# A change to a kernel

A Trainium2 kernel in raw Bass. Each change is traced through the code before it is run; then its result is given, and at the end why.

## The inputs

From the reference program:

~~~python
kernel_name = 'mk_flamingo_gated_d1_seqx_r4_f06d11'
~~~

The reference program's inputs, by name, type and shape:

~~~text
x: float32 [128, 128, 256]
ctx_768: float32 [128, 128, 192]
mask_BxS2_bf1: bool [128, 128]
g_xattn: float32 [1]
g_ffn: float32 [1]
L0_xattn_Wq: float32 [256, 256]
L0_xattn_Wk: float32 [192, 256]
L0_xattn_Wv: float32 [192, 256]
L0_xattn_Wo: float32 [256, 256]
L0_ffn_W1: float32 [1024, 256]
L0_ffn_b1: float32 [1024]
L0_ffn_W2: float32 [256, 1024]
L0_ffn_b2: float32 [256]
~~~

## The kernel

This version passes the check below. Parts that the changes do not touch are left out, as marked.

~~~python
from contextlib import ExitStack
import concourse.bass as bass
from concourse import mybir
F32 = mybir.dt.float32
F16 = mybir.dt.float16
BF16 = mybir.dt.bfloat16
I32 = mybir.dt.int32
U8 = mybir.dt.uint8
ACT = mybir.ActivationFunctionType
ALU = mybir.AluOpType
AX = mybir.AxisListType
HEADS = 16
EPS = 1e-5
NEWTON = 3
LN_B = 7
RSQRT_SEED = float(0x5F3759DF)
LN_PARTS = 5 + 3 * NEWTON
class Group:
    def __init__(self, half, parity):
        self.half, self.parity = half, parity
    def after(self, k):
        s = self.parity + k
        return Group(self.half + s // 2, s % 2)
    @property
    def n(self):
        return self.half * 2 + self.parity
    def batch(self, b):
        return self.half * 4 + (2 * self.parity + b)
def bass_gated_cross_attention_ternary_ffn(
    nc: bass.Bass, x, ctx_in, mask, g_xattn, g_ffn, wq, wk, wv, wo, w1, b1, w2, b2, out
):
    B, S, D = x.shape
    C = ctx_in.shape[2]
    FF = w1.shape[0]
    P = 128
    HD = D // HEADS
    KD = D // P
    C1 = C - P
    T = 2 * S
    NG = B // 2
    UH = 4
    UNITS = HEADS // UH
    VC = 2 * HD + 1
    FB = FF // P
    QB = 4
    NQ = B // QB
    SCALE = float(HD) ** -0.5
    HR = 3 * HD
    SR = HR + 2
    MAX_UNIT = 64.0
    LAG = 2
    HBUF = 4
    assert S == P and D == KD * P and 0 < C1 <= P and UH * S == 512 and B % 8 == 0 and FB % HBUF == 0
    x_v = x.rearrange("b s d -> s b d")
    out_v = out.rearrange("b s d -> s b d")
    ctx_v = ctx_in.rearrange("b s c -> s b c")
    with ExitStack() as top:
        def sem(name):
            return top.enter_context(nc.semaphore(name))
        def sb(name, shape, dt, where=top):
            return where.enter_context(nc.sbuf_tensor(name, shape, dt))
        xres = sb("xres", [P, B, D], F32)
        ident = sb("ident", [P, P], F32)
        ident16 = sb("ident16", [P, P], F16)
        ones = sb("ones", [P, P], F32)
        gates = sb("gates", [P, 4], F32)
        stats = sb("stats", [P, QB, 6], F32)
        meanvar = sb("meanvar", [P, QB, 2], F32)
        rstd = sb("rstd", [P, 4, QB], F32)
        gate_x, gate_f = gates[:, 2:3], gates[:, 3:4]
        one = ExitStack()
        wq_sb = sb("wq_sb", [P, KD, D], F32, one)
        wk_sb = sb("wk_sb", [P, 2, D], F32, one)
        wv_sb = sb("wv_sb", [P, 2, D], F32, one)
        wo_sb = sb("wo_sb", [P, KD, D], F32, one)
        vmask = sb("vmask", [P, B], F32, one)
        escale = sb("escale", [P, B], F32, one)
        masks = [sb(f"masks{p}", [P, 4], F32, one) for p in range(2)]
        ctx_sb = [sb(f"ctx_sb{p}", [P, 2, C], F32, one) for p in range(2)]
        xln = sb("xln", [P, 2, D], F32, one)
        xlnT = sb("xlnT", [P, KD, T], F32, one)
        ctxT = [sb(f"ctxT{p}", [P, 2, T], F32, one) for p in range(2)]
        q16 = [sb(f"q16_{p}", [P, 2, 2, KD, S], F16, one) for p in range(2)]
        k16 = sb("k16", [P, 2, 2, KD, S], F16, one)
        q_rows = [sb(f"q_rows{p}", [SR, 2, HEADS, S], F16, one) for p in range(2)]
        k_rows = [sb(f"k_rows{p}", [64, 2, HEADS, S], F16, one) for p in range(2)]
        v16 = [sb(f"v16_{p}", [P, 2, HEADS, VC], F16, one) for p in range(2)]
        prob = [sb(f"prob{p}", [P, UH * S], F32, one) for p in range(UNITS)]
        probl = [sb(f"probl{p}", [P, UH * S], F16, one) for p in range(UNITS)]
        wq_raw = prob[0][:].rearrange("p (k n) -> p k n", k=KD)
        wk_raw = prob[1][:].rearrange("p (k n) -> p k n", k=2)
        smax = sb("smax", [P, 2, HEADS], F32, one)
        smax16 = sb("smax16", [P, 2, 2 * HEADS], F16, one)
        smaxT = [sb(f"smaxT{p}", [2 * HEADS, S], F16, one) for p in range(2)]
        rsum = sb("rsum", [P, 2, HEADS], F32, one)
        attn = [sb(f"attn{p}", [P, HEADS, HD], F32, one) for p in range(2)]
        attnT = sb("attnT", [P, KD, S], F32, one)
        maskT = attnT[:, 0, :]
        one.close()
        two = ExitStack()
        w1T = sb("w1T", [P, KD, FF], F16, two)
        w2T = sb("w2T", [P, FB, D], F16, two)
        w1_raw = sb("w1_raw", [P, FB, D], F32, two)
        w2_raw = sb("w2_raw", [P, KD, FF], F32, two)
        w_neg = sb("w_neg", [P, FB * D], F16, two)
        w1_t = sb("w1_t", [P, FB, D], F16, two)
        w2_t = sb("w2_t", [P, KD, FF], F16, two)
        wstat = sb("wstat", [P, 8], F32, two)
        b1_sb = sb("b1_sb", [P, FB], F32, two)
        b2_sb = sb("b2_sb", [P, D], F32, two)
        b2g = sb("b2g", [P, D], F32, two)
        yln = sb("yln", [P, QB, D], F32, two)
        y16 = [sb(f"y16_{p}", [P, 2, KD, QB * S], F16, two) for p in range(2)]
        hid = [sb(f"hid{p}", [P, QB * S], F32, two) for p in range(HBUF)]
        hidl = [sb(f"hidl{p}", [P, QB * S], F16, two) for p in range(HBUF)]
        ystage = [sb(f"ystage{p}", [P, QB, D], F32, two) for p in range(2)]
        two.close()
        bank = [top.enter_context(nc.psum_tensor(f"bank{i}", [P, 512], F32)) for i in range(8)]
# ... lines 119 to 142 left out
        v_made, v_high, v_split = sem("v_made"), sem("v_high"), sem("v_split")
# ... lines 144 to 165 left out
        NC_SETS = 5
        def move_parts(sp, g, b, parts, src, dst, moved):
            for i, part in enumerate(parts):
                sp.dma_start(dst[g.parity][i * HD:(i + 1) * HD, b], src[:, part, b]).then_inc(moved[b], 16)
        def move_heads(sp, g, b, split, free):
            if free is not None:
                sp.wait_ge(scored, free)
            sp.wait_ge(q_split, split)
            move_parts(sp, g, b, (0, 1, 0), q16[g.parity], q_rows, q_moved)
            sp.wait_ge(k_split, split)
            move_parts(sp, g, b, (0, 0, 1), k16, k_rows, k_moved)
        def move_max(sp, g, b, copied):
            sp.wait_ge(maxT_copied, copied)
            sp.dma_start(q_rows[g.parity][HR:SR, b], smaxT[b][:]).then_inc(max_moved[b], 16)
        def load_x(sp, g):
            sp.dma_start(xres[:, bass.ds(g.batch(0), 2), :], x_v[:, bass.ds(g.batch(0), 2), :]).then_inc(
                x_in[g.parity], 16)
        def load_ctx(sp, g):
            sp.dma_start(ctx_sb[g.parity][:], ctx_v[:, bass.ds(g.batch(0), 2), :]).then_inc(
                ctx_loaded[g.parity], 16)
        def sp_group(sp, g, left):
            first = isinstance(g.half, int) and g.n == 0
            def held(value):
                return value if isinstance(value, int) else sp.snap(value)
            split1, split2 = held(g.n + 2), held(g.n + 3)
            scored_before = None if first else held(2 * UNITS * g.n)
            scored_b0 = held(2 * UNITS * g.n + UNITS)
            max_b1, max_b0 = held(g.batch(1) + 1), held(g.batch(0) + 3)
            x_past = held(2 * (g.n + 3))
            if left >= 4:
                sp.wait_ge(ln_done, x_past)
                load_x(sp, g.after(4))
            if left >= 3:
                sp.wait_ge(ctx_transposed, split1)
                load_ctx(sp, g.after(3))
            if left >= 1:
                move_heads(sp, g.after(1), 1, split1, scored_before)
            move_max(sp, g, 1, max_b1)
            if left >= 2:
                move_heads(sp, g.after(2), 0, split2, scored_b0)
            if left >= 1:
                move_max(sp, g.after(1), 0, max_b0)
        def transpose_x(pe, g, tr_free):
            for busy in tr_free:
                pe.wait_ge(*busy)
            pe.wait_ge(ln_done, 2 * (g.n + 1))
            for k in range(KD):
                for b in range(2):
                    last = pe.transpose(tr_bank[:, k * T + b * S:k * T + (b + 1) * S],
                                        xln[:, b, k * P:(k + 1) * P], ident[:])
            last.then_inc(x_transposed, 1)
            return [(xT_copied, g.n + 1)]
        def transpose_ctx(pe, g, tr_free):
            for busy in tr_free:
                pe.wait_ge(*busy)
            pe.wait_ge(ctx_loaded[g.parity], 16 * (g.half + 1))
            for b in range(2):
                pe.transpose(tr_bank[:, b * S:(b + 1) * S], ctx_sb[g.parity][:, b, 0:P], ident[:])
            for b in range(2):
                last = pe.transpose(tr_bank[0:C1, T + b * S:T + (b + 1) * S],
                                    ctx_sb[g.parity][:, b, P:C], ident[:])
            last.then_inc(ctx_transposed, 1)
            return [(ctxT_copied, g.n + 1)]
        def project_q(pe, g, m):
            if m == 0:
                pe.wait_ge(xT_copied, g.n + 1)
            for k in range(KD):
                last = pe.matmul(pj_bank[:, m * T:(m + 1) * T], wq_sb[:, k, m * P:(m + 1) * P],
                                 xlnT[:, k, :], start=(k == 0), stop=(k == KD - 1))
            if m == KD - 1:
                last.then_inc(q_made, 1)
        def project_k(pe, g, m):
            if m == 0:
                pe.wait_ge(ctxT_copied, g.n + 1)
            for k, rows in enumerate((P, C1)):
                last = pe.matmul(pj_bank[:, m * T:(m + 1) * T], wk_sb[0:rows, k, m * P:(m + 1) * P],
                                 ctxT[g.parity][0:rows, k, :], start=(k == 0), stop=(k == 1))
            if m == KD - 1:
                last.then_inc(k_made, 1)
        def project_v(pe, g, b):
            for k, rows in enumerate((P, C1)):
                last = pe.matmul(pj_bank[:, b * D:(b + 1) * D], ctxT[g.parity][0:rows, k, b * S:(b + 1) * S],
                                 wv_sb[0:rows, k, :], start=(k == 0), stop=(k == 1))
            if b == 1:
                last.then_inc(v_made, 1)
        def rough_scores(pe, g, b, u):
            n = g.batch(b) * UNITS + u
            if not (isinstance(n, int) and n < 2):
                pe.wait_ge(max_taken, n - 1)
            if u == 0:
                pe.wait_ge(k_moved[b], 16 * 3 * (g.n + 1))
                pe.wait_ge(q_moved[b], 16 * 3 * (g.n + 1))
            for c in range(UH):
                last = pe.matmul(sm_bank[u % 2][:, c * S:(c + 1) * S],
                                 q_rows[g.parity][0:HD, b, u * UH + c, :],
                                 k_rows[g.parity][0:HD, b, u * UH + c, :], start=True, stop=True)
            last.then_inc(rough_scored, 1)
        def transpose_max(pe, g, b, tr_free):
            for busy in tr_free:
                pe.wait_ge(*busy)
            n = g.batch(b)
            pe.wait_ge(max_split, n + 1)
            pe.transpose(tr_bank[0:2 * HEADS, 0:S // 2].bitcast(F16), smax16[:, b, :],
                         ident16[:]).then_inc(max_transposed, 1)
            return [(maxT_copied, n + 1)]
        def scores(pe, g, b, u):
            n = g.batch(b) * UNITS + u
            if u == 0:
                pe.wait_ge(max_moved[b], 16 * (g.n + 1))
            if not (isinstance(n, int) and n < 2):
                pe.wait_ge(exp_done, n - 1)
            for c in range(UH):
                last = pe.matmul(st_bank[u % 2][:, c * S:(c + 1) * S],
                                 k_rows[g.parity][0:SR, b, u * UH + c, :],
                                 q_rows[g.parity][0:SR, b, u * UH + c, :], start=True, stop=True)
            last.then_inc(scored, 1)
        def weigh(pe, g, b, u):
            n = g.batch(b)
            half, c0 = u // 2, u % 2 * UH
            pe.wait_ge(prob_split, n * UNITS + (u + 1))
            if b == 0 and u == 0:
                pe.wait_ge(v_masked, g.n + 1)
                pe.wait_ge(v_split, g.n + 1)
            if u % 2 == 0 and not (isinstance(n, int) and n == 0):
                pe.wait_ge(norm_read, n * 2 + (half - 1))
            for c in range(UH):
                o = pv_bank[half][:, (c0 + c) * VC:(c0 + c + 1) * VC]
                v = v16[g.parity][:, b, u * UH + c, :]
                high = prob[u][:].bitcast(BF16)[:, 2 * c * S + 1:2 * (c + 1) * S:2]
                pe.matmul(o, high, v, start=True, stop=False)
                last = pe.matmul(o, probl[u][:, c * S:(c + 1) * S], v, start=False, stop=True)
            last.then_inc(weighed, 1)
        def transpose_attn(pe, n, b, tr_free):
            for busy in tr_free:
                pe.wait_ge(*busy)
            pe.wait_ge(norm_done, 2 * n + 2)
            for k in range(KD):
                last = pe.transpose(tr_bank[:, k * S:(k + 1) * S],
                                    attn[b][:].rearrange("p h d -> p (h d)")[:, k * P:(k + 1) * P], ident[:])
            last.then_inc(attn_transposed, 1)
            return [(attnT_copied, n + 1)]
        def project_out(pe, n, tr_free):
            for busy in tr_free:
                pe.wait_ge(*busy)
            pe.wait_ge(attnT_copied, n + 1)
            for k in range(KD):
                last = pe.matmul(tr_bank[:, 0:D], attnT[:, k, :], wo_sb[:, k, :], start=(k == 0),
                                 stop=(k == KD - 1))
            last.then_inc(projected, 1)
            return [(x1_done, n + 1)]
        def pe_first(pe):
            pe.wait_ge(consts_set, NC_SETS)
            pe.wait_ge(mask_f32, 1)
            pe.transpose(st_bank[0][:, 0:B], maskT, ident[:]).then_inc(mask_transposed, 1)
            pe.wait_ge(mask_copied, 1)
            pe.matmul(st_bank[1][:, 0:B], ones[:], vmask[:], start=True, stop=True).then_inc(mask_counted, 1)
            g0, g1 = Group(0, 0), Group(0, 1)
            pe.wait_ge(ln_done, 2)
            tr = transpose_x(pe, g0, [])
            pe.wait_ge(weights_in, 16 * 6)
            pe.wait_ge(weights_permuted, 4)
            for m in range(KD):
                project_q(pe, g0, m)
            tr = transpose_ctx(pe, g0, tr)
            pe.wait_ge(q_split, 1)
            for m in range(KD):
                project_k(pe, g0, m)
            pe.wait_ge(k_split, 1)
            for b in range(2):
                project_v(pe, g0, b)
            tr = transpose_ctx(pe, g1, tr)
            pe.wait_ge(v_split, 1)
            for m in range(KD):
                project_k(pe, g1, m)
            tr = transpose_x(pe, g1, tr)
            pe.wait_ge(k_split, 2)
            for m in range(KD):
                project_q(pe, g1, m)
            tr = transpose_x(pe, g0.after(2), tr)
            for u in range(UNITS):
                rough_scores(pe, g0, 0, u)
            transpose_max(pe, g0, 0, tr)
            for u in range(2):
                rough_scores(pe, g0, 1, u)
        def pe_group(pe, g, left):
            first = isinstance(g.half, int) and g.n == 0
            before, g1, g2 = g.after(-1), g.after(1), g.after(2)
            tr = [(maxT_copied, 1)] if first else []
            rough_scores(pe, g, 1, 2)
            scores(pe, g, 0, 0)
            if not first:
                weigh(pe, before, 1, 2)
                tr = project_out(pe, g.batch(0) - 2, tr)
            rough_scores(pe, g, 1, 3)
            scores(pe, g, 0, 1)
            if not first:
                weigh(pe, before, 1, 3)
            if left >= 2:
                tr = transpose_ctx(pe, g2, tr)
                pe.wait_ge(v_split, g.n + 1)
                project_q(pe, g2, 0)
                project_q(pe, g2, 1)
            if left >= 1:
                rough_scores(pe, g1, 0, 0)
            scores(pe, g, 0, 2)
            weigh(pe, g, 0, 0)
            tr = transpose_max(pe, g, 1, tr)
            if left >= 1:
                rough_scores(pe, g1, 0, 1)
            scores(pe, g, 0, 3)
            weigh(pe, g, 0, 1)
            if not first:
                tr = transpose_attn(pe, g.batch(0) - 1, 1, tr)
            if left >= 2:
                pe.wait_ge(q_split, g.n + 3)
                project_k(pe, g2, 0)
                project_k(pe, g2, 1)
            if left >= 1:
                rough_scores(pe, g1, 0, 2)
            scores(pe, g, 1, 0)
            weigh(pe, g, 0, 2)
            if left >= 3:
                tr = transpose_x(pe, g.after(3), tr)
            if left >= 1:
                rough_scores(pe, g1, 0, 3)
            scores(pe, g, 1, 1)
            weigh(pe, g, 0, 3)
            if not first:
                tr = project_out(pe, g.batch(0) - 1, tr)
            if left >= 1:
                rough_scores(pe, g1, 1, 0)
            scores(pe, g, 1, 2)
            weigh(pe, g, 1, 0)
            if left >= 1:
                tr = transpose_max(pe, g1, 0, tr)
                if left >= 2:
                    pe.wait_ge(k_split, g.n + 3)
                else:
                    pe.wait_ge(v_split, g.n + 1)
                project_v(pe, g1, 0)
            if left >= 1:
                rough_scores(pe, g1, 1, 1)
            scores(pe, g, 1, 3)
            weigh(pe, g, 1, 1)
            tr = transpose_attn(pe, g.batch(0), 0, tr)
            if left >= 1:
                project_v(pe, g1, 1)
            if left == 0:
                tr = project_out(pe, g.batch(0), tr)
                for u in range(2, UNITS):
                    weigh(pe, g, 1, u)
                tr = transpose_attn(pe, g.batch(1), 1, tr)
                project_out(pe, g.batch(1), tr)
        def apply_x(act, g):
            act.wait_ge(ln_ready, g.n + 1)
            if not (isinstance(g.half, int) and g.n == 0):
                act.wait_ge(x_transposed, g.n)
            for b in range(2):
                act.activation(xln[:, b, :], row_of(g.batch(b)), ACT.Identity, bias=rstd[:, 3, b:b + 1],
                               scale=rstd[:, 1, b:b + 1]).then_inc(ln_done, 1)
        def copy_xT(act, g):
            act.wait_ge(x_transposed, g.n + 1)
            if not (isinstance(g.half, int) and g.n == 0):
                act.wait_ge(q_made, g.n)
            act.copy(xlnT[:].rearrange("p k t -> p (k t)"), tr_bank[:]).then_inc(xT_copied, 1)
        def copy_ctxT(act, g):
            act.wait_ge(ctx_transposed, g.n + 1)
            if not (isinstance(g.half, int) and g.n < 2):
                act.wait_ge(v_made, g.n - 1)
            act.copy(ctxT[g.parity][:, 0, :], tr_bank[:, 0:T])
            act.copy(ctxT[g.parity][0:C1, 1, :], tr_bank[0:C1, T:2 * T]).then_inc(ctxT_copied, 1)
        def by_batch(psum):
            return psum[:].rearrange("p (m b s) -> p b m s", m=KD, b=2)
        def high_q(act, g):
            act.wait_ge(q_made, g.n + 1)
            if not (isinstance(g.half, int) and g.n < 2):
                for b in range(2):
                    act.wait_ge(q_moved[b], 16 * 3 * (g.n - 1))
            act.copy(q16[g.parity][:, 0], by_batch(pj_bank)).then_inc(q_high, 1)
        def high_k(act, g):
            act.wait_ge(k_made, g.n + 1)
            if not (isinstance(g.half, int) and g.n == 0):
                for b in range(2):
                    act.wait_ge(k_moved[b], 16 * 3 * g.n)
            act.copy(k16[:, 0], by_batch(pj_bank)).then_inc(k_high, 1)
        def high_v(act, g):
            act.wait_ge(v_made, g.n + 1)
            if not (isinstance(g.half, int) and g.n < 2):
                act.wait_ge(weighed, 2 * UNITS * (g.n - 1))
            act.wait_ge(masks_picked, g.n + 1)
            for b in range(2):
                last = act.activation(v16[g.parity][:, b, :, 0:HD],
                                      pj_bank[:, b * D:(b + 1) * D].rearrange("p (h d) -> p h d", h=HEADS),
                                      ACT.Identity, bias=0.0, scale=masks[g.parity][:, b:b + 1])
            last.then_inc(v_high, 1)
        def copy_maxT(act, g, b):
            n = g.batch(b)
            act.wait_ge(max_transposed, n + 1)
            if not (isinstance(g.half, int) and g.n == 0):
                act.wait_ge(max_moved[b], 16 * g.n)
            act.copy(smaxT[b][:],
                     tr_bank[0:2 * HEADS, 0:S // 2].bitcast(F16)).then_inc(maxT_copied, 1)
        def exponentials(act, g, b, u):
            n = g.batch(b) * UNITS + u
            act.wait_ge(scored, n + 1)
            if not (isinstance(n, int) and n < UNITS):
                act.wait_ge(weighed, n - (UNITS - 1))
            act.activation(prob[u][:], st_bank[u % 2][:], ACT.Exp, bias=0.0,
                           scale=masks[g.parity][:, 2 + b:3 + b]).then_inc(exp_done, 1)
        def copy_attnT(act, n):
            act.wait_ge(attn_transposed, n + 1)
            if not (isinstance(n, int) and n == 0):
                act.wait_ge(projected, n)
            act.copy(attnT[:].rearrange("p k t -> p (k t)"), tr_bank[:, 0:KD * S]).then_inc(attnT_copied, 1)
        def act_first(act):
            act.wait_ge(gates_in, 32)
            act.activation(gates[:, 2:4], gates[:, 0:2], ACT.Tanh).then_inc(gates_set, 1)
            g0, g1 = Group(0, 0), Group(0, 1)
            apply_x(act, g0)
            copy_xT(act, g0)
            high_q(act, g0)
            copy_ctxT(act, g0)
            high_k(act, g0)
            high_v(act, g0)
            copy_ctxT(act, g1)
            high_k(act, g1)
            apply_x(act, g1)
            copy_xT(act, g1)
            high_q(act, g1)
            apply_x(act, g0.after(2))
            copy_xT(act, g0.after(2))
            copy_maxT(act, g0, 0)
        def act_group(act, g, left):
            first = isinstance(g.half, int) and g.n == 0
            g1, g2, g3 = g.after(1), g.after(2), g.after(3)
            exponentials(act, g, 0, 0)
            exponentials(act, g, 0, 1)
            if left >= 2:
                copy_ctxT(act, g2)
                high_q(act, g2)
            exponentials(act, g, 0, 2)
            copy_maxT(act, g, 1)
            exponentials(act, g, 0, 3)
            if not first:
                copy_attnT(act, g.batch(0) - 1)
            if left >= 3:
                apply_x(act, g3)
            if left >= 2:
                high_k(act, g2)
            exponentials(act, g, 1, 0)
            if left >= 3:
                copy_xT(act, g3)
            exponentials(act, g, 1, 1)
            exponentials(act, g, 1, 2)
            if left >= 1:
                copy_maxT(act, g1, 0)
            exponentials(act, g, 1, 3)
            copy_attnT(act, g.batch(0))
            if left >= 1:
                high_v(act, g1)
            if left == 0:
                copy_attnT(act, g.batch(1))
        def ln_part(dve, i, rows, step, base, ready):
            n = len(rows)
            half, y, t, shift = (rstd[:, k, 0:n] for k in range(4))
            if i > 0:
                dve.wait_ge(step, base + i)
            if i == 0:
                for b, row in enumerate(rows):
                    last = dve.bn_stats(stats[:, b, :], row)
            elif i == 1:
                dve.tensor_copy(t, stats[:, 0:n, 1])
                for b in range(n):
                    last = dve.bn_aggr(meanvar[:, b, :], stats[:, b, :])
            elif i == 2:
                last = dve.tensor_scalar(t, meanvar[:, 0:n, 1], EPS, None, ALU.add)
            elif i == 3:
                dve.tensor_scalar(y.bitcast(I32), t.bitcast(I32), -0.5, RSQRT_SEED, ALU.mult, ALU.add)
                last = dve.tensor_scalar(half, t, -0.5, None, ALU.mult)
            elif i == LN_PARTS - 1:
                dve.scalar_tensor_tensor(shift, meanvar[:, 0:n, 0], -1.0, y, ALU.mult,
                                         ALU.mult).then_inc(ready, 1)
                return
            elif i % 3 == 1:
                last = dve.tensor_tensor(t, y, y, ALU.mult)
            elif i % 3 == 2:
                last = dve.tensor_tensor(t, t, half, ALU.mult)
            else:
                last = dve.scalar_tensor_tensor(y, t, 1.5, y, ALU.add, ALU.mult)
            last.then_inc(step, 1)
        def row_of(batch):
            return xres[:, bass.ds(batch, 1), :].rearrange("p o d -> p (o d)")
        def norm_x(dve, g, parts):
            for i in parts:
                if i == 0:
                    dve.wait_ge(x_in[g.parity], 16 * (g.half + 1))
                if i == 3 and not (isinstance(g.half, int) and g.n == 0):
                    dve.wait_ge(ln_done, 2 * g.n)
                rows = [row_of(g.batch(b)) for b in range(2)] if i == 0 else (None,) * 2
                ln_part(dve, i, rows, ln_step, g.n * (LN_PARTS - 1), ln_ready)
        def low_q(dve, g):
            dve.wait_ge(q_high, g.n + 1)
            for b in range(2):
                last = dve.tensor_tensor(q16[g.parity][:, 1, b], by_batch(pj_bank)[:, b], q16[g.parity][:, 0, b],
                                         ALU.subtract)
            last.then_inc(q_split, 1)
        def low_k(dve, g):
            dve.wait_ge(k_high, g.n + 1)
            for b in range(2):
                last = dve.tensor_tensor(k16[:, 1, b], by_batch(pj_bank)[:, b], k16[:, 0, b], ALU.subtract)
            last.then_inc(k_split, 1)
        def pick_masks(pool, g):
            if not (isinstance(g.half, int) and g.n < 2):
                pool.wait_ge(weighed, 2 * UNITS * (g.n - 1))
            for c, source in ((0, vmask), (2, escale)):
                last = pool.tensor_tensor(masks[g.parity][:, c:c + 2], source[:, bass.ds(g.batch(0), 2)],
                                          ones[:, 0:2], ALU.mult)
            last.then_inc(masks_picked, 1)
            pool.wait_ge(masks_picked, g.n + 1)
            for b in range(2):
                last = pool.tensor_tensor(v16[g.parity][:, b, :, 2 * HD], ones[:, 0:HEADS],
                                          masks[g.parity][:, b:b + 1].to_broadcast([P, HEADS]), ALU.mult)
            last.then_inc(v_masked, 1)
        def low_v(dve, g):
            dve.wait_ge(v_high, g.n + 1)
            for b in range(2):
                last = dve.scalar_tensor_tensor(
                    v16[g.parity][:, b, :, HD:2 * HD],
                    pj_bank[:, b * D:(b + 1) * D].rearrange("p (h d) -> p h d", h=HEADS),
                    masks[g.parity][:, b:b + 1], v16[g.parity][:, b, :, 0:HD], ALU.mult, ALU.subtract)
            last.then_inc(v_split, 1)
        def take_max(dve, g, b, u):
            n = g.batch(b) * UNITS + u
            dve.wait_ge(rough_scored, n + 1)
            dve.tensor_reduce(smax[:, b, u * UH:(u + 1) * UH],
                              sm_bank[u % 2][:].rearrange("p (h j) -> p h j", h=UH), AX.X,
                              ALU.max).then_inc(max_taken, 1)
        def split_max(dve, g, b, between=None):
            n = g.batch(b)
            dve.wait_ge(max_taken, (n + 1) * UNITS)
            dve.tensor_scalar(smax16[:, b, 0:HEADS], smax[:, b, :], 1.0 / MAX_UNIT, None,
                              ALU.mult).then_inc(max_rounded, 1)
            if between:
                between[0](between[1])
            dve.wait_ge(max_rounded, n + 1)
            dve.scalar_tensor_tensor(smax16[:, b, HEADS:2 * HEADS], smax[:, b, :], 1.0 / MAX_UNIT,
                                     smax16[:, b, 0:HEADS], ALU.mult, ALU.subtract).then_inc(max_split, 1)
        def normalise(dve, n, b, half, between=None):
            hb = HEADS // 2
            heads = slice(half * hb, (half + 1) * hb)
            dve.wait_ge(weighed, n * UNITS + 2 * (half + 1))
            if not (isinstance(n, int) and n < 2):
                dve.wait_ge(attn_transposed, n - 1)
            pv = pv_bank[half][:, 0:hb * VC].rearrange("p (h c) -> p h c", h=hb)
            dve.reciprocal(rsum[:, b, heads], pv[:, :, 2 * HD])
            dve.tensor_reduce(attn[b][:, heads, :],
                              pv[:, :, 0:2 * HD].rearrange("p h (two d) -> p h d two", two=2), AX.X,
                              ALU.add).then_inc(norm_read, 1)
            if between:
                between[0](between[1])
            dve.wait_ge(norm_read, n * 2 + (half + 1))
            dve.tensor_tensor(attn[b][:, heads, :], attn[b][:, heads, :],
                              rsum[:, b, heads].unsqueeze(2).to_broadcast([P, hb, HD]),
                              ALU.mult).then_inc(norm_done, 1)
        def add_attention(dve, n):
            dve.wait_ge(projected, n + 1)
            row = xres[:, bass.ds(n, 1), :].rearrange("p o d -> p (o d)")
            dve.scalar_tensor_tensor(row, tr_bank[:, 0:D], gate_x, row, ALU.mult, ALU.add).then_inc(x1_done, 1)
        def dve_first(dve):
            for p in range(2):
                dve.memset(k_rows[p][32:64].rearrange("p b h s -> p (b h s)"), -MAX_UNIT).then_inc(consts_set, 1)
            dve.memset(ones[:], 1.0).then_inc(consts_set, 1)
            dve.wait_ge(mask_in, 16)
            dve.tensor_copy(maskT, escale[:].bitcast(U8)[:, 0:B]).then_inc(mask_f32, 1)
            g0, g1 = Group(0, 0), Group(0, 1)
            norm_x(dve, g0, range(LN_PARTS))
            dve.wait_ge(weights_in, 16 * 6)
            for raw, w in ((wq_raw, wq_sb), (wk_raw, wk_sb)):
                for k in range(2):
                    rows = C1 if raw is wk_raw and k == 1 else P
                    for m in range(KD):
                        last = dve.tensor_copy(
                            w[0:rows, k, m * P:(m + 1) * P].rearrange("p (d j) -> p d j", d=HD),
                            raw[0:rows, k, :].rearrange("p (j m d) -> p m d j", m=KD, d=HD)[:, m])
                    last.then_inc(weights_permuted, 1)
            dve.wait_ge(mask_transposed, 1)
            dve.tensor_copy(vmask[:], st_bank[0][:, 0:B]).then_inc(mask_copied, 1)
            dve.wait_ge(mask_counted, 1)
            dve.tensor_scalar(maskT, st_bank[1][:, 0:B], 0.5, None, ALU.is_lt)
            dve.tensor_scalar(escale[:], st_bank[1][:, 0:B], 0.5, SCALE, ALU.is_gt, ALU.mult).then_inc(mask_f32, 1)
            dve.wait_ge(mask_f32, 2)
            dve.tensor_tensor(vmask[:], vmask[:], maskT, ALU.max).then_inc(mask_set, 1)
            dve.wait_ge(mask_set, 1)
            dve.wait_ge(gates_set, 1)
            low_q(dve, g0)
            low_k(dve, g0)
            low_v(dve, g0)
            low_k(dve, g1)
            norm_x(dve, g1, range(LN_PARTS))
            norm_x(dve, g0.after(2), range(LN_PARTS))
            low_q(dve, g1)
            for u in range(UNITS):
                take_max(dve, g0, 0, u)
            split_max(dve, g0, 0)
            for u in range(2):
                take_max(dve, g0, 1, u)
            norm_x(dve, g0.after(3), range(0, LN_B))
        def dve_group(dve, g, left):
            first = isinstance(g.half, int) and g.n == 0
            g1, g2, g3, g4 = (g.after(k) for k in range(1, 5))
            def norm(i):
                if i < LN_B and left >= 4:
                    norm_x(dve, g4, (i,))
                if i >= LN_B and left >= 3:
                    norm_x(dve, g3, (i,))
            take_max(dve, g, 1, 2)
            norm(7)
            take_max(dve, g, 1, 3)
            norm(8)
            if not first:
                add_attention(dve, g.batch(0) - 2)
            split_max(dve, g, 1, (norm, 9))
            if not first:
                normalise(dve, g.batch(0) - 1, 1, 1)
            norm(10)
            if left >= 2:
                low_q(dve, g2)
            norm(11)
            if left >= 1:
                take_max(dve, g1, 0, 0)
            norm(12)
            if left >= 1:
                take_max(dve, g1, 0, 1)
            norm(13)
            normalise(dve, g.batch(0), 0, 0, (norm, 0))
            if left >= 1:
                take_max(dve, g1, 0, 2)
            norm(1)
            if left >= 2:
                low_k(dve, g2)
            norm(2)
            if left >= 1:
                take_max(dve, g1, 0, 3)
            norm(3)
            if left >= 1:
                split_max(dve, g1, 0)
            norm(4)
            normalise(dve, g.batch(0), 0, 1, (norm, 5))
            if not first:
                add_attention(dve, g.batch(0) - 1)
            norm(6)
            if left >= 1:
                take_max(dve, g1, 1, 0)
                take_max(dve, g1, 1, 1)
            normalise(dve, g.batch(1), 1, 0)
            if left >= 1:
                low_v(dve, g1)
            if left == 0:
                add_attention(dve, g.batch(0))
            if left == 0:
                normalise(dve, g.batch(1), 1, 1)
                add_attention(dve, g.batch(1))
        def low_prob(pool, g, b, u):
            n = g.batch(b) * UNITS + u
            pool.wait_ge(exp_done, n + 1)
            pool.tensor_tensor(probl[u][:], prob[u][:], prob[u][:].bitcast(BF16)[:, 1::2],
                               ALU.subtract).then_inc(prob_split, 1)
        def pool_group(pool, g, left):
            for b in range(2):
                for u in range(UNITS):
                    low_prob(pool, g, b, u)
                    if b == 1 and u == 0 and left >= 1:
                        pick_masks(pool, g.after(1))
        def over_pairs(engine, do, pairs, apart=1):
            for s in range(2):
                do(engine, Group(0, s), 2 * pairs - 1 - s)
            with engine.Fori(1, pairs - apart) as i:
                for s in range(2):
                    do(engine, Group(i, s), 2 * apart + 1 - s)
            for r in range(pairs - apart, pairs):
                for s in range(2):
                    do(engine, Group(r, s), 2 * (pairs - r) - 1 - s)
        def over_groups(engine, do, apart=1):
            over_pairs(engine, do, NG // 2, apart)
        def steps(engine, do):
            over_pairs(engine, do, NQ // 2)
        def prepare_weights_dve(dve):
            dve.wait_ge(ffn_in, 16 * 3)
            for i, raw in enumerate((w1_raw, w2_raw)):
                dve.tensor_reduce(wstat[:, i:i + 1], raw[:].rearrange("p a b -> p (a b)"), AX.X, ALU.add,
                                  apply_absolute_value=True).then_inc(w_step, 1)
            dve.wait_ge(w_summed, 1)
            half_mean = 0.5 / float(FF * D)
            dve.tensor_scalar(wstat[:, 2:4], h_bank[0][:, 0:2], half_mean, 0.5e-8, ALU.mult,
                              ALU.max).then_inc(w_step, 1)
            dve.wait_ge(w_step, 3)
            dve.tensor_scalar(wstat[:, 4:6], wstat[:, 2:4], -1.0, None, ALU.mult).then_inc(w_step, 1)
            dve.wait_ge(w_step, 4)
            for i, (raw, tern) in enumerate(((w1_raw, w1_t), (w2_raw, w2_t))):
                flat = raw[:].rearrange("p a b -> p (a b)")
                dve.tensor_scalar(w_neg[:], flat, wstat[:, 4 + i:5 + i], None, ALU.is_lt).then_inc(w_step, 1)
                dve.wait_ge(w_step, 5 + i)
                dve.scalar_tensor_tensor(tern[:].rearrange("p a b -> p (a b)"), flat, wstat[:, 2 + i:3 + i],
                                         w_neg[:], ALU.is_gt, ALU.subtract).then_inc(w_ternary, 1)
                dve.wait_ge(w_ternary, 1 + i)
            dve.wait_ge(ffn_b2_in, 16)
            dve.tensor_scalar(b2g[:], b2_sb[:], gate_f, None, ALU.mult).then_inc(b2_scaled, 1)
        def prepare_weights_pe(pe):
            pe.wait_ge(w_step, 2)
            pe.wait_ge(x1_done, B)
            pe.matmul(h_bank[0][:, 0:2], ones[:], wstat[:, 0:2], start=True, stop=True).then_inc(w_summed, 1)
            n = 0
            for i, (tern, rows, cols) in enumerate(((w1_t, FB, KD), (w2_t, KD, FB))):
                pe.wait_ge(w_ternary, i + 1)
                for c in range(cols):
                    for r in range(rows):
                        q, o = n // 8, n % 8
                        if o == 0 and q >= 2:
                            pe.wait_ge(wT_copied, q - 1)
                        last = pe.transpose(y_bank[0][q % 2][:].bitcast(F16)[:, o * P:(o + 1) * P],
                                            tern[:, r, c * P:(c + 1) * P], ident16[:])
                        n += 1
                        if o == 7:
                            last.then_inc(w_transposed, 1)
        def prepare_weights_act(act):
            flat = [w1T[:, k, :] for k in range(KD)] + [
                w2T[:, 4 * q:4 * q + 4, :].rearrange("p f d -> p (f d)") for q in range(FB // 4)]
            for q, dst in enumerate(flat):
                act.wait_ge(w_transposed, q + 1)
                act.copy(dst, y_bank[0][q % 2][:].bitcast(F16)).then_inc(wT_copied, 1)
        def norm_y(dve, g, parts):
            for i in parts:
                if i == 3 and not (isinstance(g.half, int) and g.n == 0):
                    dve.wait_ge(y_done, QB * g.n)
                rows = [row_of(g.n * QB + b) for b in range(QB)] if i == 0 else (None,) * QB
                ln_part(dve, i, rows, y_step, g.n * (LN_PARTS - 1), y_ready)
        def apply_y(act, g):
            act.wait_ge(y_ready, g.n + 1)
            if not (isinstance(g.half, int) and g.n == 0):
                act.wait_ge(y_transposed, KD * g.n)
            for b in range(QB):
                act.activation(yln[:, b, :], row_of(g.n * QB + b), ACT.Identity, bias=rstd[:, 3, b:b + 1],
                               scale=rstd[:, 1, b:b + 1]).then_inc(y_done, 1)
        def transpose_y(pe, g):
            pe.wait_ge(y_done, QB * (g.n + 1))
            for k in range(KD):
                if not (isinstance(g.half, int) and g.n == 0):
                    pe.wait_ge(y_split, KD * g.n)
                for b in range(QB):
                    last = pe.transpose(yt_bank[k][:, b * S:(b + 1) * S], yln[:, b, k * P:(k + 1) * P], ident[:])
                last.then_inc(y_transposed, 1)
        def high_y(act, g):
            for k in range(KD):
                act.wait_ge(y_transposed, KD * g.n + (k + 1))
                if k == 0 and not (isinstance(g.half, int) and g.n < 2):
                    act.wait_ge(h_made, FB * (g.n - 1))
                act.copy(y16[g.parity][:, 0, k, :], yt_bank[k][:]).then_inc(y_high, 1)
        def low_y(dve, g):
            for k in range(KD):
                dve.wait_ge(y_high, KD * g.n + (k + 1))
                dve.tensor_tensor(y16[g.parity][:, 1, k, :], yt_bank[k][:], y16[g.parity][:, 0, k, :],
                                  ALU.subtract).then_inc(y_split, 1)
# ... lines 828 to 840 left out
        def gelu(act, g, f):
            n = g.n * FB + f
            act.wait_ge(h_made, n + 1)
            if not (isinstance(n, int) and n < HBUF):
                act.wait_ge(h_used, n - (HBUF - 1))
            act.activation(hid[f % HBUF][:], h_bank[f % 2][:], ACT.Gelu, bias=b1_sb[:, f:f + 1]).then_inc(gelu_done, 1)
        def low_h(dve, g, f):
            n = g.n * FB + f
            dve.wait_ge(gelu_done, n + 1)
            dve.tensor_tensor(hidl[f % HBUF][:], hid[f % HBUF][:], hid[f % HBUF][:].bitcast(BF16)[:, 1::2],
                              ALU.subtract).then_inc(h_split, 1)
        def second(pe, g, f):
            n = g.n * FB + f
            if f == 0 and not (isinstance(g.half, int) and g.n < 2):
                pe.wait_ge(y_added, QB * (g.n - 1))
            pe.wait_ge(h_split, n + 1)
            for b in range(QB):
                o = y_bank[g.parity][b // 2][:, (b % 2) * D:(b % 2 + 1) * D]
                high = hid[f % HBUF][:].bitcast(BF16)[:, 2 * b * S + 1:2 * (b + 1) * S:2]
                pe.matmul(o, high, w2T[:, f, :], start=(f == 0 and b % 2 == 0), stop=False, skip_group_check=True)
                last = pe.matmul(o, hidl[f % HBUF][:, b * S:(b + 1) * S], w2T[:, f, :], start=False,
                                 stop=(f == FB - 1), skip_group_check=True)
            last.then_inc(h_used, 1)
        def pe_step(pe, g, left):
            first = isinstance(g.half, int) and g.n == 0
            for f in range(FB):
                hidden(pe, g, f)
                if f >= LAG:
                    second(pe, g, f - LAG)
                elif not first:
                    second(pe, Group(g.half - 1, 1) if g.parity == 0 else Group(g.half, 0), FB - LAG + f)
                if f == FB // 2 + 1 and left >= 1:
                    transpose_y(pe, g.after(1))
            if left == 0:
                for f in range(FB - LAG, FB):
                    second(pe, g, f)
        def act_step(act, g, left):
            for f in range(FB):
                gelu(act, g, f)
                if f == FB // 2 - 1 and left >= 1:
                    apply_y(act, g.after(1))
                if f == FB // 2 + 1 and left >= 1:
                    high_y(act, g.after(1))
        def add_y(dve, g):
            dve.wait_ge(h_used, FB * (g.n + 1))
            dve.wait_ge(biased, g.n + 1)
            if not (isinstance(g.half, int) and g.n < 2):
                dve.wait_ge(y_out[g.parity], 16 * g.half)
            for b in range(QB):
                o = y_bank[g.parity][b // 2][:, (b % 2) * D:(b % 2 + 1) * D]
                dve.scalar_tensor_tensor(ystage[g.parity][:, b, :], o, gate_f,
                                         xres[:, bass.ds(g.n * QB + b, 1), :].rearrange("p o d -> p (o d)"),
                                         ALU.mult, ALU.add).then_inc(y_added, 1)
        def dve_step(dve, g, left):
            first = isinstance(g.half, int) and g.n == 0
            for f in range(FB):
                low_h(dve, g, f)
                if f < 4 and left >= 1:
                    norm_y(dve, g.after(1), (range(0, 2), range(2, 8), range(8, LN_PARTS - 1),
                                             range(LN_PARTS - 1, LN_PARTS))[f])
                if f == LAG and not first:
                    add_y(dve, Group(g.half - 1, 1) if g.parity == 0 else Group(g.half, 0))
                if f == FB // 2 + 1 and left >= 1:
                    low_y(dve, g.after(1))
            if left == 0:
                add_y(dve, g)
        def pool_step(pool, g, left):
            pool.wait_ge(y_done, QB * (g.n + 1))
            rows = xres[:, bass.ds(g.n * QB, QB), :]
            pool.tensor_tensor(rows, rows, b2g[:].unsqueeze(1).to_broadcast([P, QB, D]), ALU.add).then_inc(biased, 1)
        def sp_step(sp, g, left):
            sp.wait_ge(y_added, QB * (g.n + 1))
            sp.dma_start(out_v[:, bass.ds(g.n * QB, QB), :], ystage[g.parity][:]).then_inc(y_out[g.parity], 16)
# ... lines 914 to 951 left out
        def _(pool):
            pool.memset(ident[:], 0.0).then_inc(consts_set, 1)
            pool.wait_ge(consts_set, 4)
            pool.affine_select(out=ident[:], in_=ident[:], compare_op=ALU.not_equal, fill=1.0, base=0,
                               pattern=[[-1, P]], channel_multiplier=1).then_inc(patterns_set, 1)
            pool.wait_ge(patterns_set, 1)
            pool.tensor_copy(ident16[:], ident[:]).then_inc(consts_set, 1)
            pool.wait_ge(mask_set, 1)
            pick_masks(pool, Group(0, 0))
            over_groups(pool, pool_group)
            pool.wait_ge(b2_scaled, 1)
            steps(pool, pool_step)
        @block.tensor
        def _(pe):
            pe_first(pe)
            over_groups(pe, pe_group, 2)
            prepare_weights_pe(pe)
            transpose_y(pe, Group(0, 0))
            pe.wait_ge(wT_copied, 4)
            steps(pe, pe_step)
        @block.scalar
        def _(act):
            act_first(act)
            over_groups(act, act_group, 2)
            prepare_weights_act(act)
            apply_y(act, Group(0, 0))
            high_y(act, Group(0, 0))
            steps(act, act_step)
        @block.vector
        def _(dve):
            dve_first(dve)
            over_groups(dve, dve_group, 2)
            dve.wait_ge(x1_done, B)
            prepare_weights_dve(dve)
            norm_y(dve, Group(0, 0), range(LN_PARTS))
            low_y(dve, Group(0, 0))
            steps(dve, dve_step)
_INS = ["x", "ctx_768", "mask_BxS2_bf1", "g_xattn", "g_ffn", "L0_xattn_Wq", "L0_xattn_Wk", "L0_xattn_Wv",
        "L0_xattn_Wo", "L0_ffn_W1", "L0_ffn_b1", "L0_ffn_W2", "L0_ffn_b2"]
_OUTS = [((128, 128, 256), "float32")]
def kernel(**inputs):
# ... lines 993 to 998 left out
    for name in _INS:
        a = _np.ascontiguousarray(inputs[name])
        arrays[f"in_{name}_dram"] = a
        args.append(nc.dram_tensor(f"in_{name}_dram", a.shape, _mybir.dt.from_np(a.dtype), kind="ExternalInput").ap())
    for i, (shape, dtype) in enumerate(_OUTS):
        dt = _mybir.dt.from_np(_np.dtype(dtype))
        args.append(nc.dram_tensor(f"out_{i}_dram", shape, dt, kind="ExternalOutput").ap())
# ... lines 1006 to 1010 left out
~~~

## The check

Each version is built for the chip and then run in the instruction-level simulator with its race detector on. The run must end, and the outputs must be finite and agree with the reference within bounds. A version can fail by a data race, a semaphore race, a deadlock, NaN or inf, wrong values, a read of memory that it has not written, or a refusal by the build. The simulator fills memory that was never written with NaN and refuses most reads of bytes that still belong to an earlier tile.

## Change 1, to the kernel above

~~~diff
--- before.py
+++ after.py
@@ -12,7 +12,7 @@
 HEADS = 16
 EPS = 1e-5
 NEWTON = 3
-LN_B = 7
+LN_B = 8
 RSQRT_SEED = float(0x5F3759DF)
 LN_PARTS = 5 + 3 * NEWTON
 class Group:
@@ -361,9 +361,9 @@
             if not first:
                 weigh(pe, before, 1, 3)
             if left >= 2:
-                tr = transpose_ctx(pe, g2, tr)
                 pe.wait_ge(v_split, g.n + 1)
                 project_q(pe, g2, 0)
+                tr = transpose_ctx(pe, g2, tr)
                 project_q(pe, g2, 1)
             if left >= 1:
                 rough_scores(pe, g1, 0, 0)
@@ -384,14 +384,14 @@
                 rough_scores(pe, g1, 0, 2)
             scores(pe, g, 1, 0)
             weigh(pe, g, 0, 2)
-            if left >= 3:
-                tr = transpose_x(pe, g.after(3), tr)
+            if not first:
+                tr = project_out(pe, g.batch(0) - 1, tr)
             if left >= 1:
                 rough_scores(pe, g1, 0, 3)
             scores(pe, g, 1, 1)
             weigh(pe, g, 0, 3)
-            if not first:
-                tr = project_out(pe, g.batch(0) - 1, tr)
+            if left >= 3:
+                tr = transpose_x(pe, g.after(3), tr)
             if left >= 1:
                 rough_scores(pe, g1, 1, 0)
             scores(pe, g, 1, 2)
@@ -503,8 +503,8 @@
             if left >= 2:
                 copy_ctxT(act, g2)
                 high_q(act, g2)
+            copy_maxT(act, g, 1)
             exponentials(act, g, 0, 2)
-            copy_maxT(act, g, 1)
             exponentials(act, g, 0, 3)
             if not first:
                 copy_attnT(act, g.batch(0) - 1)
@@ -513,9 +513,9 @@
             if left >= 2:
                 high_k(act, g2)
             exponentials(act, g, 1, 0)
+            exponentials(act, g, 1, 1)
             if left >= 3:
                 copy_xT(act, g3)
-            exponentials(act, g, 1, 1)
             exponentials(act, g, 1, 2)
             if left >= 1:
                 copy_maxT(act, g1, 0)
@@ -679,47 +679,47 @@
                 if i >= LN_B and left >= 3:
                     norm_x(dve, g3, (i,))
             take_max(dve, g, 1, 2)
-            norm(7)
-            take_max(dve, g, 1, 3)
             norm(8)
             if not first:
                 add_attention(dve, g.batch(0) - 2)
-            split_max(dve, g, 1, (norm, 9))
+            norm(9)
+            take_max(dve, g, 1, 3)
+            split_max(dve, g, 1, (norm, 10))
             if not first:
                 normalise(dve, g.batch(0) - 1, 1, 1)
-            norm(10)
+            norm(11)
             if left >= 2:
                 low_q(dve, g2)
-            norm(11)
+            norm(12)
             if left >= 1:
                 take_max(dve, g1, 0, 0)
-            norm(12)
+            norm(13)
             if left >= 1:
                 take_max(dve, g1, 0, 1)
-            norm(13)
-            normalise(dve, g.batch(0), 0, 0, (norm, 0))
+            normalise(dve, g.batch(0), 0, 0)
             if left >= 1:
                 take_max(dve, g1, 0, 2)
-            norm(1)
+            if not first:
+                add_attention(dve, g.batch(0) - 1)
             if left >= 2:
                 low_k(dve, g2)
+            if left >= 1:
+                take_max(dve, g1, 0, 3)
+                split_max(dve, g1, 0)
+            norm(0)
+            normalise(dve, g.batch(0), 0, 1, (norm, 1))
             norm(2)
             if left >= 1:
-                take_max(dve, g1, 0, 3)
+                take_max(dve, g1, 1, 0)
             norm(3)
             if left >= 1:
-                split_max(dve, g1, 0)
+                take_max(dve, g1, 1, 1)
             norm(4)
-            normalise(dve, g.batch(0), 0, 1, (norm, 5))
-            if not first:
-                add_attention(dve, g.batch(0) - 1)
+            normalise(dve, g.batch(1), 1, 0, (norm, 5))
             norm(6)
             if left >= 1:
-                take_max(dve, g1, 1, 0)
-                take_max(dve, g1, 1, 1)
-            normalise(dve, g.batch(1), 1, 0)
-            if left >= 1:
                 low_v(dve, g1)
+            norm(7)
             if left == 0:
                 add_attention(dve, g.batch(0))
             if left == 0:
~~~

### Trace

1. The diff by hunk.
 - `LN_B` 7→8: the split of layer-norm parts between `dve_first` and `dve_group`; `stats`, `meanvar`, `rstd`, `ln_step`, `ln_ready`.
 - PE: `transpose_ctx(g2)` moves behind `project_q(g2, 0)`; `tr_bank`, `pj_bank`.
 - PE: `project_out(b0-1)` and `transpose_x(g3)` swap slots (b0 is `g.batch(0)`); `tr_bank`, `x1_done`, `xT_copied`.
 - ACT: `copy_maxT(g,1)` precedes `exponentials(g,0,2)`.
 - ACT: `exponentials(g,1,1)` precedes `copy_xT(g3)`.
 - DVE: new order of `norm`, `take_max`, `add_attention`, `split_max`, `normalise`; `sm_bank`, `smax`, `pv_bank`, `xres`.

2. Layer-norm parts. `LN_PARTS` is 14, with 13 `ln_step` increments per group; part i waits for `base + i`, base = 13·n. `dve_first` now runs `range(0, 8)` of group 3. Part 3 there waits `ln_done` ≥ 6, met by `apply_x` of groups 0 to 2 in `act_first`.
 The new `dve_group` calls 8, 9, 10 (inside `split_max`), 11, 12, 13, 0, 1 (inside `normalise`), 2, 3, 4, 5 (inside `normalise`), 6, 7: each once, in order. In group 0, parts 8 to 13 serve group 3 and parts 0 to 7 serve group 4. In the tail, `left >= 4` starts the same group that the next trip finishes under `left >= 3`. Part 8 of group 3 waits 39+8 = 47, and eight earlier increments give exactly 47.

3. Can parts of group 4 overwrite what group 3 still needs? Part 13 of group 3, which reads `meanvar` and `y`, precedes part 0 of group 4 on DVE, and part 1 of group 4 waits for part 0's `ln_step` increment, which covers part 13 too. Part 3 rewrites `y`, which `apply_x` reads as scale, and waits `ln_done` ≥ 2·4 = 8, group 3's applies. `shift` is rewritten later still. `t` and `half` are not read by ACT. Each read of a just-written value still has its `step` wait. Closed.

4. PE, `project_q(g2, 0)` first. `pe.wait_ge(v_split, g.n + 1)` still stands in front of it, so `pj_bank` is drained of v. Its `xT_copied` ≥ n+3 comes from `copy_xT(g2)`, in the previous ACT group or in `act_first`. `transpose_ctx` writes the other bank under `tr` = `x1_done` ≥ b0-1, or `maxT_copied` ≥ 1 in group 0. `copy_ctxT(g2)` still precedes `high_q(g2)` on ACT, and neither PE instruction needs ACT past `exponentials(g,0,1)`. No cycle.

5. The `tr_bank` chain. For n ≥ 1: `transpose_max(g,1)` → `maxT_copied`; `transpose_attn(b0-1)` waits for it and returns `attnT_copied` ≥ b0; `project_out(b0-1)` waits for that and returns `x1_done` ≥ b0; `transpose_x(g3)` waits for that and returns `xT_copied`; `transpose_max(g1,0)` waits for that. Every user passes its list on.
 Group 0 gives `transpose_x` the `maxT_copied` list. With `left` 2 or 1, `transpose_max(g1,0)` receives `x1_done`; with `left` 0, `transpose_attn(b0)` does. At the start of a later group `tr = []`, and `project_out(b0-2)` itself waits `attnT_copied` ≥ b0-1, the copy of the bank's last user. Closed.

6. Does DVE's earlier `add_attention(b0-1)` deadlock? It waits `projected` ≥ b0. PE before that needs:
 - `rough_scores(g1,0,2)`: `max_taken` through (g1,0,0), earlier on DVE.
 - `project_k(g2)`: `q_split` ≥ n+3, from `low_q(g2)`, earlier.
 - `transpose_attn(b0-1)`: `norm_done` ≥ 2·b0, from `normalise(b0-1,1,1)`, earlier.
 - `scores(g,1,0)`: `max_moved[1]` and exp (0,2); ACT reaches both.
 - `weigh(g,0,2)`: `norm_read` ≥ 2·b0, earlier.
 - `project_out`: `attnT_copied` ≥ b0, from ACT's copy behind exp (0,3), whose scores precede it on PE.
 None needs `low_k(g2)` or `take_max(g1,0,3)`, which now follow. `rough_scores(g1,0,3)` sits behind `project_out` on PE and its `take_max` behind `add_attention` on DVE: consistent.

7. The other early placement: `add_attention(b0-2)` before `take_max(g,1,3)`. PE issues `project_out(b0-2)` before `rough_scores(g,1,3)`, which needs only `max_taken` through (1,1). It first runs `weigh(before,1,2)`, whose `norm_read` ≥ 2(b0-1) was met in the last trip. `split_max(g,1)` follows all four takes. Closed.

8. ACT swaps. `copy_maxT(g,1)` needs `transpose_max(g,1)`, behind `scores(g,0,2)` and `weigh(g,0,0)` on PE. `scores` n needs exp n-2, so (0,2) needs exp (0,0), and `weigh(g,0,0)` needs pool's split of (0,0); exp (0,2) is not required. `max_split` needs no later ACT work. PE's `scores(g,0,3)` needs exp (0,1), done.
 `copy_xT(g3)` behind exp (1,1): that exp needs `scores(g,1,1)`, which PE issues before `transpose_x`. Exp (1,2) then waits behind `copy_xT`, so behind `transpose_x`, so behind `add_attention(b0-1)`, reachable by step 6. `scores(g,1,2)` needs exp (1,0) only.

9. Is `apply_x(g3)` reachable? It needs part 13, on DVE behind `take_max(g1,0,0)`. `rough_scores(g1,0,0)` needs `k_moved`/`q_moved` from SP's previous trip and `max_taken` through (g,1,2). ACT then runs `high_k(g2)`, needing `k_moved` of g1: SP's `move_heads(g1,1)` rests on the previous trip's splits. Fine. Part 0 of g4 needs `load_x(g4)`, SP's first act, held only by `ln_done` through g2.

10. The rest of DVE. `normalise(b0,0,0)` needs `weigh(g,0,1)`, on PE ahead of `rough_scores(g1,0,2)`. `normalise(b0,0,1)` needs `weigh(g,0,3)`, ahead of `transpose_x`. Part 3 follows `take_max(g1,1,0)` and needs only `apply_x(g3)`. `take_max(g1,1,1)` needs PE past `project_v(g1,0)`, whose `k_split` ≥ n+3 and `max_split` came earlier. `normalise(b0+1,1,0)` waits `weighed` ≥ 4(b0+1)+2 and `attn_transposed` ≥ b0, both reached. `low_v(g1)` needs `high_v(g1)` at ACT's end, whose `copy_attnT(b0)` needs `norm_done` ≥ 2·b0+2, earlier.

11. Overwrites. `sm_bank` writes still wait `max_taken` ≥ n-1. `smax16[:, 0]` is rewritten after `take_max(g1,0,3)`, whose rough score PE issued after `transpose_max(g,0)`; the Trainium skill's tensor page has matmuls complete in program order. `smax[:, 1]` is retaken after `split_max(g1,0)`, whose `max_taken` wait counts `take_max(g1,0,3)` and so covers `split_max(g,1)`, earlier on DVE. `weigh(g,1,0)` waits `norm_read` ≥ 2·b0+1. The `x1_done` order b0-2, b0-1 is unchanged. Nothing open.

12. Forecast: no slot, count or order fails, and no shape or operand is new. The riskiest move is `transpose_x` into `tr_bank` straight after `project_out`; `return [(x1_done, n + 1)]`, passed on as its `tr_free`, orders it behind the DVE read, and step 6 shows that read can be reached. A pass is expected.

Verdict before the run: it passes the check (chance of passing: 93 in 100).

### Result

The version passed the check.

## Why change 1 passed

A near version failed with a data race:

~~~text
RaceCondition: Single-core race (core 0)
WRITE(v16_1) without proper synchronization with prior op WRITE(v16_1) which is DVE instruction #143, but this WRITE is only synchronized with DVE instructions through #142.
Prior Instruction I-4625 : DVE TensorScalarPtr wait:S[v_high]>=2 out=[dt.float16@v16_1_set+16:[[1056, 128], [33, 16], [1, 16]]] in=[dt.float32@bank1_set:[[512, 128], [1, 256]], dt.float32@masks1_set:[[4, 128], [1, 1]], dt.float16@v16_1_set:[[1056, 128], [33, 16], [1, 16]]] op0=AluOpType.mult reverse0=False op1=AluOpType.subtract reverse1=False apply_transpose=False is_tensor_scalar_addr=False is_scalar_tensor_tensor=True is_tensor_tensor_scan=False negate_second_output=False 
[cut]
~~~

From that version to this one:

~~~diff
--- before.py
+++ after.py
@@ -721,6 +721,4 @@
                 low_v(dve, g1)
             norm(7)
-            if left >= 1:
-                low_v(dve, g1)
             if left == 0:
                 add_attention(dve, g.batch(0))
~~~

The reordering holds because each moved wait is fed by work its issuers can still reach. The tightest place is `tr_bank`: `transpose_x` now follows `project_out`, and `return [(x1_done, n + 1)]` makes it wait for `add_attention`. That read's own wait, `projected`, needs no DVE work placed after it.

The near version differs only by a second `low_v(dve, g1)` after `norm(7)`. Its message names a write to `v16_1`, offset 16, waiting `v_high` ≥ 2: the b = 0 write of `low_v` for group 1. The later write is not named; it is likely the same write in the repeated call. The call's only wait is `dve.wait_ge(v_high, g.n + 1)`, already met, and DVE nowhere waits for the increment of `last.then_inc(v_split, 1)`, so no wait orders the two writes. If so, the message shows that queue order on DVE did not satisfy the checker for this pair of writes.

In the passing version one `low_v` per group leaves a single writer of these columns, and their next rewrite, two groups later, follows `act.wait_ge(weighed, 2 * UNITS * (g.n - 1))` through `v_high`. The duplicate would also have counted `v_split` twice per group, letting `pe.wait_ge(v_split, g.n + 1)` pass early (not run).

On a chip. No chip run of this version is shown, and a pass in the simulator leaves that open.

The trace in hindsight. The forecast was right. Steps 5 and 6 decided it: the `tr_bank` chain stays closed, and the earlier `add_attention(b0-1)` waits `projected` ≥ b0, which needs nothing after it on DVE. Recounted: part 8 of group 3 waits 39 + 8 = 47; part 3 of group 4 waits `ln_done` ≥ 8; `weigh(g,0,2)` waits `norm_read` ≥ 2·b0. All agree with the code. The simulator's pass settles the deadlock doubts of steps 6 to 10 and the overwrite doubts of steps 3 and 11 for the checker only.

To carry over. When a schedule of per-group helper calls is reshuffled, count that each producing call occurs exactly once per group, since a repeat off the tensor engine can find its wait already met and rewrite its output unordered. For each moved user of a shared PSUM bank, follow the list of release waits to a reader that can still be reached.
